# A change to a kernel

A Trainium2 kernel in Tile for eight cores. Each change is traced through the code before it is run; then its result is given, and at the end why.

## The inputs

From the reference program:

~~~python
kernel_name = 'mk_cond_resid_d1_seqx_r2_7c2c72'
_drawn_inputs = setup_float32
def setup_float32(seed: int=0):
    np.random.seed(seed)
    _w = jnp.asarray
    def _rec_inputs():
        import jax
        import jax.numpy as jnp
        _rk = jax.random.key(0)
        x = 7.22e-05 + 1 * jax.random.normal(jax.random.fold_in(_rk, 1), (32, 512, 512), jnp.float32)
        _lenS = 512 - jax.random.randint(jax.random.fold_in(_rk, 7), (32,), 0, max(1, 512 // 4) + 1, jnp.int32)
        _lenS2 = 512 - jax.random.randint(jax.random.fold_in(_rk, 8), (32,), 0, max(1, 512 // 4) + 1, jnp.int32)
        cond_512 = 0.0061147 + 1.02565 * jax.random.normal(jax.random.fold_in(_rk, 11), (32, 256), jnp.float32)
        return (x, cond_512)
    x, cond_512 = _rec_inputs()
    def _L0_cond_setup():
        import jax, jax.numpy as jnp
        import numpy as np
        import math
        HEAD_NUM = 16
        EPS = 1e-08
        def modulated_linear(x, s, aff_w, aff_b, w, b):
            style = s @ aff_w.T + aff_b
            w_mod = w[None, :, :] * style[:, None, :]
            demod = jax.lax.rsqrt(jnp.sum(w_mod * w_mod, axis=2) + EPS)
            w_mod = w_mod * demod[:, :, None]
            return jnp.einsum('bni,boi->bno', x, w_mod) + b
        key = jax.random.key(0)
        ks = jax.random.split(key, 6)
        B, N, F, S = (8, 512, 512, 256)
        return {'x': jax.random.normal(ks[0], (B, N, F), dtype=jnp.float32), 's': jax.random.normal(ks[1], (B, S), dtype=jnp.float32), 'k_aff_w': jax.random.normal(ks[2], (F, S), dtype=jnp.float32) * 0.02, 'k_aff_b': jnp.ones((F,), dtype=jnp.float32), 'k_w': jax.random.normal(ks[3], (F, F), dtype=jnp.float32) * 0.02, 'k_b': jnp.zeros((F,), dtype=jnp.float32), 'o_aff_w': jax.random.normal(ks[4], (F, S), dtype=jnp.float32) * 0.02, 'o_aff_b': jnp.ones((F,), dtype=jnp.float32), 'o_w': jax.random.normal(ks[5], (F, F), dtype=jnp.float32) * 0.02, 'o_b': jnp.zeros((F,), dtype=jnp.float32)}
    _L0_cond_all = _L0_cond_setup()
    _L0_cond_in = {k: v for k, v in _L0_cond_all.items() if k in ('k_aff_w', 'k_aff_b', 'k_w', 'k_b', 'o_aff_w', 'o_aff_b', 'o_w', 'o_b')}
    del _L0_cond_all
    return {'x': x, 'cond_512': cond_512, 'L0_cond_k_aff_w': _L0_cond_in['k_aff_w'], 'L0_cond_k_aff_b': _L0_cond_in['k_aff_b'], 'L0_cond_k_w': _L0_cond_in['k_w'], 'L0_cond_k_b': _L0_cond_in['k_b'], 'L0_cond_o_aff_w': _L0_cond_in['o_aff_w'], 'L0_cond_o_aff_b': _L0_cond_in['o_aff_b'], 'L0_cond_o_w': _L0_cond_in['o_w'], 'L0_cond_o_b': _L0_cond_in['o_b']}
def setup_float32(seed=0):
    import zlib
    import numpy as np
    out = dict(_drawn_inputs(seed))
    spreads = {'L0_cond_k_aff_b': (1.0, 0.2),
     'L0_cond_k_b': (0.0, 0.1),
     'L0_cond_o_aff_b': (1.0, 0.2),
     'L0_cond_o_b': (0.0, 0.1)}
    factors = {}
    for name, (base, spread) in spreads.items():
        noise = np.random.default_rng([zlib.crc32(name.encode()), seed]).standard_normal(out[name].shape)
        drawn = base * np.exp(spread * noise) if base else spread * noise
        out[name] = jnp.asarray(drawn.astype(out[name].dtype))
    for name, factor in factors.items():
        out[name] = (out[name] * factor).astype(out[name].dtype)
    return out
def setup_inputs():
    return {k: jnp.asarray(v).astype(jnp.bfloat16) for k, v in setup_float32(0).items()}
~~~

## The kernel

This version passes the check below.

~~~python
import numpy as np
import ml_dtypes
import concourse.tile as tile
from concourse import mybir, bass
from concourse.kernels.custom_comms.operand import get_peer_info
from concourse.libnrt import ArmIdentity
BF = mybir.dt.bfloat16
F32 = mybir.dt.float32
AL = mybir.AluOpType
AF = mybir.ActivationFunctionType
AX = mybir.AxisListType
ET = mybir.EngineType
CORES = ("core_a", "core_b", "hbm")
NCH = 4
PIECES = [[(0, 0, 512), (1, 0, 512)]] * 3 + [[(0, 0, 256), (1, 0, 256), (0, 256, 512), (1, 256, 512)]]
SCALE = 1.0 / (32.0 ** 0.5)
def input_shard_spec():
    return {"x": (CORES, None, None), "cond_512": (CORES, None)}
def _rank_pa(arm, r):
    base = arm.logical - arm.logical % 8
    for k in range(128):
        a = ArmIdentity(k, n=128)
        if a.logical == base + r:
            return a.pa
def _consts():
    c = np.zeros((128, 304), np.float32)
    c[:, 0:128] = np.eye(128)
    for k in range(128):
        for m in range(128):
            if k // 32 == m // 32:
                c[k, 128 + m] = 1.0 if k % 2 == m % 2 else 2.0 ** 80
        c[k, 256 + k % 32] = 1.0
    for ic in range(4):
        c[ic, 288 + ic * 4:288 + ic * 4 + 4] = 1.0
    return c.astype(ml_dtypes.bfloat16)
def kernel(tc, ins, outs):
    nc = tc.nc
    out = outs[0]
    PE, ACT, DVE, POOL, SP = nc.tensor, nc.scalar, nc.vector, nc.gpsimd, nc.sync
    x = ins["x"]
    of = out[:, :, :]
    cdram = nc.inline_tensor(_consts(), name="kconsts")
    mm = PE.matmul
    with (
        tc.sbuf_pool(name="st", bufs=1) as st,
        tc.sbuf_pool(name="db", bufs=1) as db,
        tc.psum_pool(name="ps", bufs=1) as pp,
    ):
        def bank(k):
            return pp.tile([128, 512], F32, name=f"b{k}", tag=f"b{k}")
        def bank16(k):
            return pp.tile([128, 1024], BF, name=f"h{k}", tag=f"b{k}")
        def two(k):
            return pp.tile([128, 1024], F32, name=f"w{k}", tag=f"w{k}")
        def two16(k):
            return pp.tile([128, 2048], BF, name=f"v{k}", tag=f"w{k}")
        cst = st.tile([128, 304], BF, name="cst")
        identF = st.tile([128, 128], F32, name="identF")
        cond = st.tile([4, 256], BF, name="cond")
        ow = st.tile([128, 4, 512], BF, name="ow")
        kb16 = st.tile([16, 4, 32], BF, name="kb16")
        abk4 = st.tile([4, 128], BF, name="abk4")
        abo4 = st.tile([4, 128], BF, name="abo4")
        obb = st.tile([128, 512], BF, name="obb")
        X = [st.tile([128, 4, 512], BF, name=f"X{i}") for i in range(NCH)]
        Wk = st.tile([128, 4, 4, 512], BF, name="Wk")
        Wo = st.tile([128, 16, 512], BF, name="Wo")
        condT = st.tile([128, 2, 4], BF, name="condT")
        stk = st.tile([128, 4, 4], F32, name="stk")
        sto = st.tile([128, 4, 4], F32, name="sto")
        stk2 = st.tile([128, 4, 4], BF, name="stk2")
        sto2 = st.tile([128, 4, 4], BF, name="sto2")
        sto4 = st.tile([128, 16], F32, name="sto4")
        lnk = st.tile([128, 16], F32, name="lnk")
        lno = st.tile([128, 16], F32, name="lno")
        dmk = st.tile([128, 4, 4], F32, name="dmk")
        dmo = st.tile([128, 4, 4], F32, name="dmo")
        demk = st.tile([128, 16], F32, name="demk")
        kbT = st.tile([128, 16], F32, name="kbT")
        eps = st.tile([128, 1], F32, name="eps")
        junk = st.tile([128, 1], F32, name="junk")
        V = st.tile([128, 16, 4, 33], BF, name="V")
        recv = {}
        for i in range(NCH):
            for k in PIECES[i]:
                recv[i, k] = st.tile([128, 7, 2, k[2] - k[1]], BF, name=f"r{i}_{k[0]}_{k[1]}")
        ident = cst[:, 0:128]
        Lm = cst[:, 128:256]
        Im = cst[:, 256:288]
        ind = cst[0:4, 288:304]
        xT, K, E, att, attT, S, T = {}, {}, {}, {}, {}, {}, {}
        order = [(i, k) for i in range(NCH) for k in PIECES[i]]
        souts = [recv[p][:] for p in order]
        def load():
            affk = T["affk"] = db.tile([128, 4, 256], BF, name="affk", tag="aff")
            kw = T["kw"] = db.tile([128, 4, 512], BF, name="kw", tag="kw")
            ACT.dma_start(out=cst[:], in_=cdram[:, :])
            SP.dma_start(out=cond[:], in_=ins["cond_512"][:, :])
            SP.dma_start(out=affk[:], in_=ins["L0_cond_k_aff_w"][:, :].rearrange("(a p) s -> p a s", p=128))
            ACT.dma_start(out=abk4[:], in_=ins["L0_cond_k_aff_b"][:].rearrange("(a p) -> a p", a=4))
            SP.dma_start(out=kw[:], in_=ins["L0_cond_k_w"][:, :].rearrange("(a p) s -> p a s", p=128))
            loadx(0)
            ACT.dma_start(out=kb16[:], in_=ins["L0_cond_k_b"][:].rearrange("(a p) -> a p", a=16).unsqueeze(1).to_broadcast([16, 4, 32]))
            affo = T["affo"] = db.tile([128, 4, 256], BF, name="affo", tag="affo")
            SP.dma_start(out=affo[:], in_=ins["L0_cond_o_aff_w"][:, :].rearrange("(a p) s -> p a s", p=128))
            loadx(1)
            SP.dma_start(out=abo4[:], in_=ins["L0_cond_o_aff_b"][:].rearrange("(a p) -> a p", a=4))
            SP.dma_start(out=ow[:], in_=ins["L0_cond_o_w"][:, :].rearrange("(a p) s -> p a s", p=128))
            SP.dma_start(out=obb[:], in_=ins["L0_cond_o_b"][:].unsqueeze(0).to_broadcast([128, 512]))
            for i in range(2, NCH):
                loadx(i)
        def loadx(i):
            SP.dma_start(out=X[i][:], in_=x[:, i * 128:(i + 1) * 128, :].rearrange("c n f -> n c f"))
        def do_xb(i):
            POOL.tensor_tensor(X[i][:], X[i][:], obb[:].unsqueeze(1).to_broadcast([128, 4, 512]), AL.add)
        def do_xT(i, ks=(4, 5)):
            xT[i] = db.tile([128, 4, 4, 128], BF, name="xT", tag="xT")
            for hf in range(2):
                b = bank16(ks[hf])
                for j in range(8):
                    ic, c = 2 * hf + j // 4, j % 4
                    PE.transpose(b[:, j * 128:(j + 1) * 128], X[i][:, c, ic * 128:(ic + 1) * 128], ident)
                dst = xT[i][:, 2 * hf:2 * hf + 2, :, :].rearrange("p a c n -> p (a c n)")
                if hf == 0:
                    ACT.copy(dst, b[:])
                else:
                    DVE.tensor_copy(dst, b[:])
        def trans_aff(a, b):
            for sc in range(2):
                for ic in range(4):
                    PE.transpose(b[:, sc * 512 + ic * 128:sc * 512 + ic * 128 + 128], a[:, ic, sc * 128:(sc + 1) * 128], ident)
        def trans_w(w, b):
            for j in range(16):
                ic, oc = j // 4, j % 4
                PE.transpose(b[:, j * 128:(j + 1) * 128], w[:, oc, ic * 128:(ic + 1) * 128], ident)
        def style(sb, ab, affT):
            mm(sb[:, 0:16], ab[:], ind, start=True, stop=False, skip_group_check=True)
            for ic in range(4):
                for sc in range(2):
                    mm(sb[:, ic * 4:ic * 4 + 4], affT[:, sc, ic * 128:(ic + 1) * 128], condT[:, sc, :], start=False, stop=(ic == 3 and sc == 1), skip_group_check=True)
        def demod(b, w2, s2, ln, dm):
            for oc in range(4):
                for ic in range(4):
                    mm(b[:, oc * 4:oc * 4 + 4], w2[:, ic, oc * 128:(oc + 1) * 128], s2[:, ic, :], start=(ic == 0), stop=(ic == 3), skip_group_check=True)
            ACT.activation(ln[:], b[:, 0:16], AF.Ln, bias=eps[:])
            ACT.activation(dm[:].rearrange("p a c -> p (a c)"), ln[:], AF.Exp, scale=-0.5)
        def shuffle(b, src, dst):
            bv = b[:, 0:16].rearrange("p (a e) -> p a e", e=4)
            for e in range(4):
                for c in range(4):
                    mm(bv[32 * c:32 * c + 32, :, e], identF[:, 32 * e:32 * e + 32], src[:, :, c], start=True, stop=True, skip_group_check=True)
            DVE.tensor_copy(dst[:], b[:, 0:16])
        def prep_k():
            affkT = db.tile([128, 2, 512], BF, name="affkT", tag="affT")
            wkT = db.tile([128, 4, 512], BF, name="wkT", tag="E")
            wk2 = T["wk2"] = db.tile([128, 4, 512], BF, name="wk2", tag="att")
            b = bank16(4)
            for sc in range(2):
                PE.transpose(b[:, sc * 4:sc * 4 + 4], cond[:, sc * 128:(sc + 1) * 128], ident[0:4, 0:4])
            DVE.tensor_copy(condT[:].rearrange("p a c -> p (a c)"), b[:, 0:8])
            b = bank16(5)
            trans_aff(T["affk"], b)
            DVE.tensor_copy(affkT[:].rearrange("p a c -> p (a c)"), b[:])
            sb = bank(6)
            style(sb, abk4, affkT)
            w = two16("A")
            trans_w(T["kw"], w)
            DVE.tensor_copy(stk[:].rearrange("p a c -> p (a c)"), sb[:, 0:16])
            DVE.tensor_tensor(stk2[:], stk[:], stk[:], AL.mult)
            for hf in range(2):
                ACT.copy(wkT[:, 2 * hf:2 * hf + 2, :].rearrange("p a n -> p (a n)"), w[:, hf * 1024:(hf + 1) * 1024])
            for ic in range(4):
                for c in range(4):
                    if c == 3:
                        POOL.tensor_scalar(Wk[:, ic, c, :], wkT[:, ic, :], stk[:, ic, c:c + 1], None, op0=AL.mult)
                    else:
                        DVE.tensor_scalar(Wk[:, ic, c, :], wkT[:, ic, :], stk[:, ic, c:c + 1], None, op0=AL.mult)
            do_xT(0)
            for hf in range(2):
                ACT.activation(wk2[:, 2 * hf:2 * hf + 2, :].rearrange("p a n -> p (a n)"), w[:, hf * 1024:(hf + 1) * 1024], AF.Square)
        def prep_k2():
            b = bank(7)
            demod(b, T["wk2"], stk2, lnk, dmk)
            b = bank(6)
            mm(b[:, 0:16], kb16[:].rearrange("p a b -> p (a b)"), ident[0:16, 0:16], start=True, stop=True)
            DVE.tensor_copy(kbT[:], b[:, 0:16])
        def prep_o1():
            affoT = db.tile([128, 2, 512], BF, name="affoT", tag="affT")
            wo2 = T["wo2"] = db.tile([128, 4, 512], BF, name="wo2", tag="kw")
            b = bank16(4)
            trans_aff(T["affo"], b)
            DVE.tensor_copy(affoT[:].rearrange("p a c -> p (a c)"), b[:])
            for hf in range(2):
                b = bank16(5 + hf)
                for j in range(8):
                    ic, oc = 2 * hf + j // 4, j % 4
                    PE.transpose(b[:, j * 128:(j + 1) * 128], ow[:, oc, ic * 128:(ic + 1) * 128], ident)
                ACT.activation(wo2[:, 2 * hf:2 * hf + 2, :].rearrange("p a n -> p (a n)"), b[:], AF.Square)
            sb = bank(7)
            style(sb, abo4, affoT)
            DVE.tensor_copy(sto[:].rearrange("p a c -> p (a c)"), sb[:, 0:16])
            DVE.tensor_tensor(sto2[:], sto[:], sto[:], AL.mult)
        def prep_o2():
            dg = T["dg"] = db.tile([128, 4, 4, 128], BF, name="dg", tag="attT")
            b = bank(4)
            demod(b, T["wo2"], sto2, lno, dmo)
            b = bank(5)
            shuffle(b, sto, sto4)
            for oc in range(4):
                for c in range(4):
                    POOL.tensor_scalar(dg[:, oc, c, :], ident, dmo[:, oc, c:c + 1], None, op0=AL.mult)
        def prep_o3(hs):
            dg = T["dg"]
            for h in hs:
                b = bank(4 + h % 4)
                for oc in range(4):
                    for c in range(4):
                        mm(b[32 * c:32 * c + 32, oc * 128:(oc + 1) * 128], ow[:, oc, h * 32:h * 32 + 32], dg[:, oc, c, :], start=True, stop=True, skip_group_check=True)
                if h % 2:
                    DVE.tensor_scalar(Wo[:, h, :], b[:], sto4[:, h:h + 1], None, op0=AL.mult)
                else:
                    ACT.activation(Wo[:, h, :], b[:], AF.Copy, scale=sto4[:, h:h + 1])
        def do_kx(i, g, k, mid=None):
            if g == 0:
                K[i] = db.tile([128, 16, 4, 16, 2], BF, name="K", tag="K")
            b = bank(k)
            for hh in range(4):
                h = 4 * g + hh
                for ic in range(4):
                    for c in range(4):
                        mm(b[32 * c:32 * c + 32, hh * 128:hh * 128 + 128], Wk[:, ic, c, h * 32:h * 32 + 32], xT[i][:, ic, c, :], start=(ic == 0), stop=(ic == 3), skip_group_check=True)
            T["kxb", g] = b
        def kx_evac(i, g):
            b = T["kxb", g]
            for hh in range(4):
                h = 4 * g + hh
                ACT.activation(K[i][:, :, :, h, :].rearrange("p e q t -> p t q e"), b[:, hh * 128:hh * 128 + 128].rearrange("p (t q e) -> p t q e", q=4, t=2), AF.Identity, bias=kbT[:, h:h + 1], scale=demk[:, h:h + 1])
        def do_V(i):
            for hf in range(2):
                b = bank16(6 + hf)
                for j in range(8):
                    p = hf * 8 + j
                    PE.transpose(b[:, j * 128:(j + 1) * 128], K[i][:, p, :, :, :].rearrange("p q h t -> p (q h t)"), ident)
                ACT.copy(V[:, hf * 8:hf * 8 + 8, :, 0:32], b[:].rearrange("p (a c d) -> p a c d", a=8, c=4))
        def do_S(i, cp):
            b = S[i, cp] = two("AB"[cp])
            for cc_ in range(2):
                c = 2 * cp + cc_
                for p in range(16):
                    for q in range(4):
                        a = K[i][32 * c:32 * c + 32, p, q, :, :]
                        mm(b[32 * q:32 * q + 32, cc_ * 512 + p * 32:cc_ * 512 + p * 32 + 32], a.rearrange("p h t -> p (h t)"), a.rearrange("p h t -> p t h"), start=(p == 0), stop=False, skip_group_check=True)
            mx = db.tile([128, 32, 2], F32, name="mx", tag="mx", bufs=2)
            DVE.tensor_reduce(mx[:], b[:].rearrange("p (a t j) -> p a t j", a=32, t=2), AX.X, AL.max, negate=True)
            nm = db.tile([128, 32, 2], BF, name="nm", tag="nm", bufs=2)
            DVE.tensor_scalar(nm[:], mx[:], -1e-20, None, op0=AL.min)
            D = S[i, cp, "D"] = db.tile([128, 32, 16, 2], BF, name="D", tag="D", bufs=2)
            DVE.tensor_tensor(D[:], nm[:].unsqueeze(2).to_broadcast([128, 32, 16, 2]),
                              Im.rearrange("p (h t) -> p h t", t=2).unsqueeze(1).to_broadcast([128, 32, 16, 2]), AL.mult)
        def do_D(i, c):
            b = S[i, c // 2][:, (c % 2) * 512:(c % 2) * 512 + 512]
            D = S[i, c // 2, "D"][:, (c % 2) * 16:(c % 2) * 16 + 16, :, :]
            mm(b, Lm, D.rearrange("p a h t -> p a t h"), start=False, stop=True, skip_group_check=True)
            if c == 0:
                E[i] = db.tile([128, 4, 512], BF, name="E", tag="E")
            ACT.activation(E[i][:, c, :], b, AF.Exp, scale=SCALE)
        def do_AV(i, q):
            if q == 0:
                att[i] = db.tile([128, 4, 8, 32, 2], BF, name="att", tag="att")
                attT[i] = db.tile([128, 16, 2, 4, 16], BF, name="attT", tag="attT")
            b = two("AB"[q % 2])
            for p in range(16):
                o = (p // 8) * 512 + (p % 8) * 33
                for c in range(4):
                    mm(b[32 * c:32 * c + 32, o:o + 33], E[i][32 * q:32 * q + 32, c, p * 32:p * 32 + 32], V[32 * q:32 * q + 32, p, c, :], start=True, stop=True, skip_group_check=True)
            rz = db.tile([128, 2, 8], F32, name="rz", tag="rz", bufs=2)
            bv = b[:].rearrange("p (f x) -> p f x", f=2)[:, :, 0:264].rearrange("p f (a d) -> p f a d", d=33)
            DVE.reciprocal(rz[:], bv[:, :, :, 32])
            for f in range(2):
                DVE.tensor_tensor(att[i][:, q, f * 4:f * 4 + 4, :, :].rearrange("p a d b -> p a b d"),
                                  bv[:, f, :, 0:32].rearrange("p (a b) d -> p a b d", b=2),
                                  rz[:, f, :].rearrange("p (a b) -> p a b", b=2).unsqueeze(3).to_broadcast([128, 4, 2, 32]), AL.mult)
            dst = attT[i][:].rearrange("p h t q e -> p (h t q e)").bitcast(F32).rearrange("p (h t q e) -> p q e t h", h=16, t=2, q=4)[:, q]
            DVE.transpose(dst, att[i][:, q].rearrange("p a d b -> p (a d b)").bitcast(F32))
        def O_part(i, hs, bs, o0, o1):
            for h in hs:
                for c in range(4):
                    lhs = attT[i][32 * c:32 * c + 32, h, :, :, :].rearrange("p t q e -> p (t q e)")
                    mm(bs[c][:, 0:o1 - o0], lhs, Wo[32 * c:32 * c + 32, h, o0:o1], start=(h == 0), stop=(h == 15))
        def Y(i, c0, c1, o0, o1):
            if i < NCH - 1:
                return X[i][:, c0:c1, o0:o1]
            if "Y" not in T:
                T["Y"] = db.tile([128, 2, 4, 256], BF, name="Y", tag="K")
            return T["Y"][:, o0 // 256, c0:c1, :]
        def O_evac(i, bs, o0, o1, cs):
            for c in cs:
                DVE.tensor_tensor(Y(i, c, c + 1, o0, o1)[:, 0], bs[c][:, 0:o1 - o0], X[i][:, c, o0:o1], AL.add)
        def send(cc, i, ks):
            for arm in tc.SwitchCoreId([ET.Pool, ET.SP], n=128):
                me = arm.logical % 8
                for k in ks:
                    src = Y(i, 2 * k[0], 2 * k[0] + 2, k[1], k[2])
                    sm = cc.sems[order.index((i, k))]
                    if me:
                        info = get_peer_info(arm.pa, _rank_pa(arm, 0))
                        cc.remote_dma(recv[i, k][:, me - 1], src, remote_sem=sm, pid=info.peer_pid,
                                      routing_id=info.peer_routing_id, dma_engine_mask=info.peer_dma_mask,
                                      local_sem=cc.sems[len(order)])
                        if (i, k) == order[-1]:
                            n = bin(info.peer_dma_mask).count("1")
                            cc.wait_inc(cc.sems[len(order)], n * len(order), acquire_for_writing=[X[j][:] for j in range(NCH - 1)] + [T["Y"][:]], block_collective=True)
                    else:
                        if (i, k) == order[0]:
                            cc.wait_entry_barrier(synchronizes=[recv[order[0]][:]])
                        dst = of[:, i * 128:(i + 1) * 128, k[1]:k[2]].rearrange("(r c) n f -> n r c f", c=4)
                        SP.dma_start(out=dst[:, 0, 2 * k[0]:2 * k[0] + 2, :], in_=src)
                        tot = sum(bin(get_peer_info(_rank_pa(arm, r), arm.pa).peer_dma_mask).count("1") for r in range(1, 8))
                        cc.wait_inc(sm, tot, acquire=[recv[i, k][:]])
                        for c in range(2):
                            SP.dma_start(out=dst[:, 1:8, 2 * k[0] + c, :], in_=recv[i, k][:, :, c, :])
        with tc.collective(replica_groups=[list(range(8))], shared_outs=souts, sems=len(order) + 1) as cc:
            with tc.manual_schedule(engines={ET.PE, ET.Activation, ET.DVE, ET.Pool, ET.SP}):
                DVE.memset(junk[:], 1.0)
                load()
                ACT.activation(junk[:], junk[:], AF.Ln)
                POOL.memset(eps[:], 1e-8)
                POOL.memset(V[:, :, :, 32:33], 1.0)
                POOL.tensor_copy(identF[:], ident)
                prep_k()
                prep_k2()
                do_kx(0, 0, 4)
                shuffle(bank(7), dmk, demk)
                kx_evac(0, 0)
                for g in range(1, 4):
                    do_kx(0, g, 4 + g)
                    kx_evac(0, g)
                do_xb(0)
                do_xT(1)
                prep_o1()
                for i in range(NCH):
                    nx = i + 1 < NCH
                    do_S(i, 0)
                    if i == 0:
                        prep_o2()
                    do_V(i)
                    do_S(i, 1)
                    if nx:
                        do_xb(i + 1)
                    bs = None if i == 0 else [bank(4 + c) for c in range(4)]
                    for c in range(4):
                        if i:
                            O_part(i - 1, range(4 * c, 4 * c + 4), bs, 0, 512)
                        else:
                            prep_o3(range(4 * c, 4 * c + 4))
                        do_D(i, c)
                    if i:
                        O_evac(i - 1, bs, 0, 512, range(4))
                        send(cc, i - 1, PIECES[i - 1])
                    for q in range(4):
                        do_AV(i, q)
                        if nx:
                            do_kx(i + 1, q, 4 + q)
                            kx_evac(i + 1, q)
                    if i + 2 < NCH:
                        do_xT(i + 2)
                i = NCH - 1
                for half in range(2):
                    if half == 0:
                        bs = [bank(4 + c) for c in range(4)]
                    else:
                        wa, wb = two("A"), two("B")
                        bs = [wa[:, 0:512], wa[:, 512:1024], wb[:, 0:512], wb[:, 512:1024]]
                    O_part(i, range(16), bs, half * 256, half * 256 + 256)
                    for cp in range(2):
                        O_evac(i, bs, half * 256, half * 256 + 256, (2 * cp, 2 * cp + 1))
                        send(cc, i, [(cp, half * 256, half * 256 + 256)])
~~~

## The check

Each version is built for the chip and then run in the instruction-level simulator with its race detector on. The run must end, and the outputs must be finite and agree with the reference within bounds. A version can fail by a data race, a semaphore race, a deadlock, NaN or inf, wrong values, a read of memory that it has not written, or a refusal by the build. The simulator fills memory that was never written with NaN and refuses most reads of bytes that still belong to an earlier tile. Tile gives a tile its slot at its first write; tiles of one tag take their slots in the order in which the code first writes them, while other ready work may be reordered; a deadlock over slots is found when the kernel is built. The race detector takes semaphore waits and drains, with what follows from them, as order. Queue order serves between TensorE's matmuls and transposes, except in the row-tile case below; on another engine it does not order a compute instruction's write after an earlier compute instruction's read, whatever the distance. It also counts as data races, when nothing orders them, two engines on one PSUM bank and 32-partition quadrant, reads included; two matmuls from different row tiles of one tiling mode into one bank and quadrant; and two Pool instructions in which different Q7 cores both read or both write the same 16 partitions, the cores being counted from each operand's start partition. A wait on an engine's compute instruction covers its earlier compute instructions. Most reads of SBUF or PSUM bytes last written under another tensor's name are refused, padding included.

## Change 1, to the kernel above

~~~diff
--- before.py
+++ after.py
@@ -23,13 +23,15 @@
         if a.logical == base + r:
             return a.pa
 def _consts():
-    c = np.zeros((128, 304), np.float32)
+    c = np.zeros((128, 308), np.float32)
     c[:, 0:128] = np.eye(128)
     for k in range(128):
         for m in range(128):
             if k // 32 == m // 32:
                 c[k, 128 + m] = 1.0 if k % 2 == m % 2 else 2.0 ** 80
         c[k, 256 + k % 32] = 1.0
+    for k in range(128):
+        c[k, 304 + (k // 32) % 2] = 1.0
     for ic in range(4):
         c[ic, 288 + ic * 4:288 + ic * 4 + 4] = 1.0
     return c.astype(ml_dtypes.bfloat16)
@@ -54,32 +56,27 @@
             return pp.tile([128, 1024], F32, name=f"w{k}", tag=f"w{k}")
         def two16(k):
             return pp.tile([128, 2048], BF, name=f"v{k}", tag=f"w{k}")
-        cst = st.tile([128, 304], BF, name="cst")
+        cst = st.tile([128, 308], BF, name="cst")
         identF = st.tile([128, 128], F32, name="identF")
         cond = st.tile([4, 256], BF, name="cond")
-        ow = st.tile([128, 4, 512], BF, name="ow")
         kb16 = st.tile([16, 4, 32], BF, name="kb16")
         abk4 = st.tile([4, 128], BF, name="abk4")
         abo4 = st.tile([4, 128], BF, name="abo4")
         obb = st.tile([128, 512], BF, name="obb")
-        X = [st.tile([128, 4, 512], BF, name=f"X{i}") for i in range(NCH)]
+        X = [st.tile([128, 4, 512], BF, name=f"X{i}") for i in range(2)] + [None, None]
+        mk = st.tile([128, 2], F32, name="mk")
         Wk = st.tile([128, 4, 4, 512], BF, name="Wk")
         Wo = st.tile([128, 16, 512], BF, name="Wo")
         condT = st.tile([128, 2, 4], BF, name="condT")
         stk = st.tile([128, 4, 4], F32, name="stk")
         sto = st.tile([128, 4, 4], F32, name="sto")
         stk2 = st.tile([128, 4, 4], BF, name="stk2")
-        sto2 = st.tile([128, 4, 4], BF, name="sto2")
-        sto4 = st.tile([128, 16], F32, name="sto4")
         lnk = st.tile([128, 16], F32, name="lnk")
-        lno = st.tile([128, 16], F32, name="lno")
         dmk = st.tile([128, 4, 4], F32, name="dmk")
-        dmo = st.tile([128, 4, 4], F32, name="dmo")
         demk = st.tile([128, 16], F32, name="demk")
         kbT = st.tile([128, 16], F32, name="kbT")
         eps = st.tile([128, 1], F32, name="eps")
-        junk = st.tile([128, 1], F32, name="junk")
-        V = st.tile([128, 16, 4, 33], BF, name="V")
+        V2 = st.tile([128, 16, 4, 2, 33], BF, name="V2")
         recv = {}
         for i in range(NCH):
             for k in PIECES[i]:
@@ -92,13 +89,15 @@
         order = [(i, k) for i in range(NCH) for k in PIECES[i]]
         souts = [recv[p][:] for p in order]
         def load():
-            affk = T["affk"] = db.tile([128, 4, 256], BF, name="affk", tag="aff")
-            kw = T["kw"] = db.tile([128, 4, 512], BF, name="kw", tag="kw")
+            pk = T["pk"] = db.tile([128, 4096], BF, name="pk", tag="K2")
+            kw = T["kw"] = pk[:, 0:2048].rearrange("p (a s) -> p a s", a=4)
+            affk = T["affk"] = pk[:, 2048:3072].rearrange("p (a s) -> p a s", a=4)
+            ow = T["ow"] = db.tile([128, 4, 512], BF, name="ow", tag="X2")
             ACT.dma_start(out=cst[:], in_=cdram[:, :])
             SP.dma_start(out=cond[:], in_=ins["cond_512"][:, :])
-            SP.dma_start(out=affk[:], in_=ins["L0_cond_k_aff_w"][:, :].rearrange("(a p) s -> p a s", p=128))
+            SP.dma_start(out=affk, in_=ins["L0_cond_k_aff_w"][:, :].rearrange("(a p) s -> p a s", p=128))
             ACT.dma_start(out=abk4[:], in_=ins["L0_cond_k_aff_b"][:].rearrange("(a p) -> a p", a=4))
-            SP.dma_start(out=kw[:], in_=ins["L0_cond_k_w"][:, :].rearrange("(a p) s -> p a s", p=128))
+            SP.dma_start(out=kw, in_=ins["L0_cond_k_w"][:, :].rearrange("(a p) s -> p a s", p=128))
             loadx(0)
             ACT.dma_start(out=kb16[:], in_=ins["L0_cond_k_b"][:].rearrange("(a p) -> a p", a=16).unsqueeze(1).to_broadcast([16, 4, 32]))
             affo = T["affo"] = db.tile([128, 4, 256], BF, name="affo", tag="affo")
@@ -107,9 +106,9 @@
             SP.dma_start(out=abo4[:], in_=ins["L0_cond_o_aff_b"][:].rearrange("(a p) -> a p", a=4))
             SP.dma_start(out=ow[:], in_=ins["L0_cond_o_w"][:, :].rearrange("(a p) s -> p a s", p=128))
             SP.dma_start(out=obb[:], in_=ins["L0_cond_o_b"][:].unsqueeze(0).to_broadcast([128, 512]))
-            for i in range(2, NCH):
-                loadx(i)
         def loadx(i):
+            if X[i] is None:
+                X[i] = db.tile([128, 4, 512], BF, name=f"X{i}", tag=f"X{i}")
             SP.dma_start(out=X[i][:], in_=x[:, i * 128:(i + 1) * 128, :].rearrange("c n f -> n c f"))
         def do_xb(i):
             POOL.tensor_tensor(X[i][:], X[i][:], obb[:].unsqueeze(1).to_broadcast([128, 4, 512]), AL.add)
@@ -151,7 +150,7 @@
                     mm(bv[32 * c:32 * c + 32, :, e], identF[:, 32 * e:32 * e + 32], src[:, :, c], start=True, stop=True, skip_group_check=True)
             DVE.tensor_copy(dst[:], b[:, 0:16])
         def prep_k():
-            affkT = db.tile([128, 2, 512], BF, name="affkT", tag="affT")
+            affkT = T["pk"][:, 3072:4096].rearrange("p (a c) -> p a c", a=2)
             wkT = db.tile([128, 4, 512], BF, name="wkT", tag="E")
             wk2 = T["wk2"] = db.tile([128, 4, 512], BF, name="wk2", tag="att")
             b = bank16(4)
@@ -160,7 +159,7 @@
             DVE.tensor_copy(condT[:].rearrange("p a c -> p (a c)"), b[:, 0:8])
             b = bank16(5)
             trans_aff(T["affk"], b)
-            DVE.tensor_copy(affkT[:].rearrange("p a c -> p (a c)"), b[:])
+            DVE.tensor_copy(T["pk"][:, 3072:4096], b[:])
             sb = bank(6)
             style(sb, abk4, affkT)
             w = two16("A")
@@ -185,41 +184,50 @@
             mm(b[:, 0:16], kb16[:].rearrange("p a b -> p (a b)"), ident[0:16, 0:16], start=True, stop=True)
             DVE.tensor_copy(kbT[:], b[:, 0:16])
         def prep_o1():
-            affoT = db.tile([128, 2, 512], BF, name="affoT", tag="affT")
-            wo2 = T["wo2"] = db.tile([128, 4, 512], BF, name="wo2", tag="kw")
+            ow = T["ow"]
+            tq = db.tile([128, 2048], BF, name="tq", tag="attT")
+            affoT = tq[:, 0:1024].rearrange("p (a c) -> p a c", a=2)
+            ld = T["ld"] = tq[:, 1024:2048].bitcast(F32)
+            wo2 = T["wo2"] = db.tile([128, 4, 512], BF, name="wo2", tag="att")
+            woT = T["woT"] = db.tile([128, 4, 512], BF, name="woT", tag="X3")
             b = bank16(4)
             trans_aff(T["affo"], b)
-            DVE.tensor_copy(affoT[:].rearrange("p a c -> p (a c)"), b[:])
+            DVE.tensor_copy(tq[:, 0:1024], b[:])
             for hf in range(2):
                 b = bank16(5 + hf)
                 for j in range(8):
                     ic, oc = 2 * hf + j // 4, j % 4
                     PE.transpose(b[:, j * 128:(j + 1) * 128], ow[:, oc, ic * 128:(ic + 1) * 128], ident)
                 ACT.activation(wo2[:, 2 * hf:2 * hf + 2, :].rearrange("p a n -> p (a n)"), b[:], AF.Square)
+                DVE.tensor_copy(woT[:, 2 * hf:2 * hf + 2, :].rearrange("p a n -> p (a n)"), b[:])
             sb = bank(7)
             style(sb, abo4, affoT)
+            sto2 = T["sto2"] = db.tile([128, 4, 128], BF, name="sto2", tag="affo")
             DVE.tensor_copy(sto[:].rearrange("p a c -> p (a c)"), sb[:, 0:16])
-            DVE.tensor_tensor(sto2[:], sto[:], sto[:], AL.mult)
+            ACT.activation(sto2[:].rearrange("p a (c r) -> p (a c) r", r=32), sb[:, 0:16].unsqueeze(2).to_broadcast([128, 16, 32]), AF.Square)
+            loadx(2)
         def prep_o2():
-            dg = T["dg"] = db.tile([128, 4, 4, 128], BF, name="dg", tag="attT")
+            ld, wo2, sto2 = T["ld"], T["wo2"], T["sto2"]
             b = bank(4)
-            demod(b, T["wo2"], sto2, lno, dmo)
-            b = bank(5)
-            shuffle(b, sto, sto4)
-            for oc in range(4):
-                for c in range(4):
-                    POOL.tensor_scalar(dg[:, oc, c, :], ident, dmo[:, oc, c:c + 1], None, op0=AL.mult)
+            for ic in range(4):
+                mm(b[:], sto2[:, ic, :], wo2[:, ic, :], start=(ic == 0), stop=(ic == 3))
+            ACT.activation(ld, b[:], AF.Ln, bias=eps[:])
+            ACT.activation(ld, ld, AF.Exp, scale=-0.5)
+            R = T["R"] = db.tile([128, 4, 4, 4, 32], BF, name="R", tag="att")
+            for ic in range(4):
+                (POOL if ic % 2 else DVE).tensor_tensor(
+                    R[:, ic], ident.rearrange("p (e d) -> p e d", e=4).unsqueeze(2).to_broadcast([128, 4, 4, 32]),
+                    sto[:, ic, :].unsqueeze(1).unsqueeze(3).to_broadcast([128, 4, 4, 32]), AL.mult)
         def prep_o3(hs):
-            dg = T["dg"]
+            ld, R, woT = T["ld"], T["R"], T["woT"]
             for h in hs:
                 b = bank(4 + h % 4)
-                for oc in range(4):
-                    for c in range(4):
-                        mm(b[32 * c:32 * c + 32, oc * 128:(oc + 1) * 128], ow[:, oc, h * 32:h * 32 + 32], dg[:, oc, c, :], start=True, stop=True, skip_group_check=True)
-                if h % 2:
-                    DVE.tensor_scalar(Wo[:, h, :], b[:], sto4[:, h:h + 1], None, op0=AL.mult)
+                mm(b[:], R[:, h // 4, h % 4].rearrange("p c d -> p (c d)"), woT[:, h // 4, :], start=True, stop=True)
+                if h % 3 == 1:
+                    ACT.copy(Wo[:, h, :], b[:])
+                    POOL.tensor_tensor(Wo[:, h, :], Wo[:, h, :], ld, AL.mult)
                 else:
-                    ACT.activation(Wo[:, h, :], b[:], AF.Copy, scale=sto4[:, h:h + 1])
+                    DVE.tensor_tensor(Wo[:, h, :], b[:], ld, AL.mult)
         def do_kx(i, g, k, mid=None):
             if g == 0:
                 K[i] = db.tile([128, 16, 4, 16, 2], BF, name="K", tag="K")
@@ -235,21 +243,25 @@
             for hh in range(4):
                 h = 4 * g + hh
                 ACT.activation(K[i][:, :, :, h, :].rearrange("p e q t -> p t q e"), b[:, hh * 128:hh * 128 + 128].rearrange("p (t q e) -> p t q e", q=4, t=2), AF.Identity, bias=kbT[:, h:h + 1], scale=demk[:, h:h + 1])
+        def do_K2(i, hf):
+            if hf == 0:
+                T["K2"] = db.tile([128, 64, 2, 32], BF, name="K2", tag="K2")
+            for x_ in range(2):
+                DVE.tensor_scalar(T["K2"][:, hf * 32:hf * 32 + 32, x_, :], K[i][:, hf * 8:hf * 8 + 8].rearrange("p a q h t -> p (a q) (h t)"), mk[:, x_:x_ + 1], None, op0=AL.mult)
         def do_V(i):
             for hf in range(2):
                 b = bank16(6 + hf)
                 for j in range(8):
-                    p = hf * 8 + j
-                    PE.transpose(b[:, j * 128:(j + 1) * 128], K[i][:, p, :, :, :].rearrange("p q h t -> p (q h t)"), ident)
-                ACT.copy(V[:, hf * 8:hf * 8 + 8, :, 0:32], b[:].rearrange("p (a c d) -> p a c d", a=8, c=4))
+                    PE.transpose(b[:, j * 128:(j + 1) * 128], K[i][:, hf * 8 + j].rearrange("p q h t -> p (q h t)"), ident)
+                for x_ in range(2):
+                    ACT.activation(V2[:, hf * 8:hf * 8 + 8, :, x_, 0:32], b[:].rearrange("p (a c d) -> p a c d", a=8, c=4), AF.Copy, scale=mk[:, x_:x_ + 1])
         def do_S(i, cp):
             b = S[i, cp] = two("AB"[cp])
-            for cc_ in range(2):
-                c = 2 * cp + cc_
-                for p in range(16):
-                    for q in range(4):
-                        a = K[i][32 * c:32 * c + 32, p, q, :, :]
-                        mm(b[32 * q:32 * q + 32, cc_ * 512 + p * 32:cc_ * 512 + p * 32 + 32], a.rearrange("p h t -> p (h t)"), a.rearrange("p h t -> p t h"), start=(p == 0), stop=False, skip_group_check=True)
+            for p in range(16):
+                for q in range(4):
+                    m = p * 4 + q
+                    mm(b[32 * q:32 * q + 32, p * 64:p * 64 + 64], K[i][64 * cp:64 * cp + 64, p, q].rearrange("p h t -> p (h t)"),
+                       T["K2"][64 * cp:64 * cp + 64, m].rearrange("p x (h t) -> p x t h", t=2), start=(p % 8 == 0), stop=False, skip_group_check=True)
             mx = db.tile([128, 32, 2], F32, name="mx", tag="mx", bufs=2)
             DVE.tensor_reduce(mx[:], b[:].rearrange("p (a t j) -> p a t j", a=32, t=2), AX.X, AL.max, negate=True)
             nm = db.tile([128, 32, 2], BF, name="nm", tag="nm", bufs=2)
@@ -258,34 +270,38 @@
             DVE.tensor_tensor(D[:], nm[:].unsqueeze(2).to_broadcast([128, 32, 16, 2]),
                               Im.rearrange("p (h t) -> p h t", t=2).unsqueeze(1).to_broadcast([128, 32, 16, 2]), AL.mult)
         def do_D(i, c):
-            b = S[i, c // 2][:, (c % 2) * 512:(c % 2) * 512 + 512]
-            D = S[i, c // 2, "D"][:, (c % 2) * 16:(c % 2) * 16 + 16, :, :]
+            cp, f = c // 2, c % 2
+            b = S[i, cp][:, f * 512:f * 512 + 512]
+            D = S[i, cp, "D"][:, f * 16:f * 16 + 16, :, :]
             mm(b, Lm, D.rearrange("p a h t -> p a t h"), start=False, stop=True, skip_group_check=True)
             if c == 0:
-                E[i] = db.tile([128, 4, 512], BF, name="E", tag="E")
-            ACT.activation(E[i][:, c, :], b, AF.Exp, scale=SCALE)
-        def do_AV(i, q):
-            if q == 0:
-                att[i] = db.tile([128, 4, 8, 32, 2], BF, name="att", tag="att")
-                attT[i] = db.tile([128, 16, 2, 4, 16], BF, name="attT", tag="attT")
-            b = two("AB"[q % 2])
-            for p in range(16):
-                o = (p // 8) * 512 + (p % 8) * 33
-                for c in range(4):
-                    mm(b[32 * c:32 * c + 32, o:o + 33], E[i][32 * q:32 * q + 32, c, p * 32:p * 32 + 32], V[32 * q:32 * q + 32, p, c, :], start=True, stop=True, skip_group_check=True)
+                E[i] = db.tile([128, 2, 16, 2, 32], BF, name="E", tag="E")
+            ACT.activation(E[i][:, cp, f * 8:f * 8 + 8].rearrange("p a x m -> p (a x m)"), b, AF.Exp, scale=SCALE)
+        def do_AV(i, u):
+            hf, qp = u // 2, u % 2
+            if u == 0:
+                att[i] = db.tile([128, 4, 2, 2, 2, 32, 2], BF, name="att", tag="att")
+                attT[i] = db.tile([128, 16, 2, 64], BF, name="attT", tag="attT")
+            b = two("AB"[u % 2])
+            bv = b[:].rearrange("p (f y) -> p f y", f=2)[:, :, 0:264].rearrange("p f (x e d) -> p f x e d", x=2, d=33)
+            for f in range(2):
+                for e in range(4):
+                    p = hf * 8 + f * 4 + e
+                    for c in range(4):
+                        mm(bv[32 * c:32 * c + 32, f, :, e, :], E[i][64 * qp:64 * qp + 64, c // 2, p, c % 2, :], V2[64 * qp:64 * qp + 64, p, c, :, :], start=True, stop=True, skip_group_check=True)
+            bz = bv.rearrange("p f x e d -> p f (x e) d")
             rz = db.tile([128, 2, 8], F32, name="rz", tag="rz", bufs=2)
-            bv = b[:].rearrange("p (f x) -> p f x", f=2)[:, :, 0:264].rearrange("p f (a d) -> p f a d", d=33)
-            DVE.reciprocal(rz[:], bv[:, :, :, 32])
+            DVE.reciprocal(rz[:], bz[:, :, :, 32])
             for f in range(2):
-                DVE.tensor_tensor(att[i][:, q, f * 4:f * 4 + 4, :, :].rearrange("p a d b -> p a b d"),
-                                  bv[:, f, :, 0:32].rearrange("p (a b) d -> p a b d", b=2),
-                                  rz[:, f, :].rearrange("p (a b) -> p a b", b=2).unsqueeze(3).to_broadcast([128, 4, 2, 32]), AL.mult)
-            dst = attT[i][:].rearrange("p h t q e -> p (h t q e)").bitcast(F32).rearrange("p (h t q e) -> p q e t h", h=16, t=2, q=4)[:, q]
-            DVE.transpose(dst, att[i][:, q].rearrange("p a d b -> p (a d b)").bitcast(F32))
+                DVE.tensor_tensor(att[i][:, u, :, f].rearrange("p x a d b -> p x a b d"),
+                                  bz[:, f, :, 0:32].rearrange("p (x a b) d -> p x a b d", b=2, x=2),
+                                  rz[:, f, :].rearrange("p (x a b) -> p x a b", b=2, x=2).unsqueeze(4).to_broadcast([128, 2, 2, 2, 32]), AL.mult)
+            dst = attT[i][:].rearrange("p h t m -> p (h t m)").bitcast(F32).rearrange("p (h t qp x hf k) -> p hf qp x k t h", h=16, t=2, qp=2, x=2, hf=2)[:, hf, qp]
+            DVE.transpose(dst, att[i][:, u].rearrange("p x f a d b -> p (x f a d b)").bitcast(F32))
         def O_part(i, hs, bs, o0, o1):
             for h in hs:
                 for c in range(4):
-                    lhs = attT[i][32 * c:32 * c + 32, h, :, :, :].rearrange("p t q e -> p (t q e)")
+                    lhs = attT[i][32 * c:32 * c + 32, h].rearrange("p t m -> p (t m)")
                     mm(bs[c][:, 0:o1 - o0], lhs, Wo[32 * c:32 * c + 32, h, o0:o1], start=(h == 0), stop=(h == 15))
         def Y(i, c0, c1, o0, o1):
             if i < NCH - 1:
@@ -321,11 +337,12 @@
                             SP.dma_start(out=dst[:, 1:8, 2 * k[0] + c, :], in_=recv[i, k][:, :, c, :])
         with tc.collective(replica_groups=[list(range(8))], shared_outs=souts, sems=len(order) + 1) as cc:
             with tc.manual_schedule(engines={ET.PE, ET.Activation, ET.DVE, ET.Pool, ET.SP}):
-                DVE.memset(junk[:], 1.0)
+                ACT.preload_act_table_set("natural_log_exp_and_others")
                 load()
-                ACT.activation(junk[:], junk[:], AF.Ln)
                 POOL.memset(eps[:], 1e-8)
-                POOL.memset(V[:, :, :, 32:33], 1.0)
+                POOL.tensor_copy(mk[:], cst[:, 304:306])
+                for x_ in range(2):
+                    POOL.tensor_copy(V2[:, :, :, x_, 32], mk[:, x_:x_ + 1].unsqueeze(2).to_broadcast([128, 16, 4]))
                 POOL.tensor_copy(identF[:], ident)
                 prep_k()
                 prep_k2()
@@ -340,6 +357,8 @@
                 prep_o1()
                 for i in range(NCH):
                     nx = i + 1 < NCH
+                    do_K2(i, 0)
+                    do_K2(i, 1)
                     do_S(i, 0)
                     if i == 0:
                         prep_o2()
@@ -354,6 +373,8 @@
                         else:
                             prep_o3(range(4 * c, 4 * c + 4))
                         do_D(i, c)
+                    if i == 0:
+                        loadx(3)
                     if i:
                         O_evac(i - 1, bs, 0, 512, range(4))
                         send(cc, i - 1, PIECES[i - 1])
~~~

### Trace

1. Hunks, in order.
- `_consts`/`cst`: 304 to 308 columns; 304 and 305 hold parity masks of `k // 32`.
- Static tiles: `ow`, `X[2]`, `X[3]`, `sto2`, `sto4`, `lno`, `dmo`, `junk` and `V` go; `mk` and `V2` (two masked copies) come.
- `load`: `kw`, `affk` and `affkT` become slices of `pk` (tag `K2`); `ow` takes tag `X2`; `loadx` allocates lazily.
- `prep_o1`: `tq` (tag `attT`), `wo2` (`att`), `woT` (`X3`), `sto2` (`affo`), and `loadx(2)`.
- `prep_o2`/`prep_o3`: `ld`, `R` (`att`) and full-array matmuls into banks 4 to 7.
- `do_K2`, `do_V`, `do_S`, `do_D`: 64-row contraction with masks; `E` has a new layout.
- `do_AV`, `O_part`: new `att`/`attT` layouts, with four visits `u = (hf, qp)`.
- Main: table preload, `mk` and mask columns in `V2`, `do_K2` calls, `loadx(3)`.

2. Does SBUF still hold everything? With 32-byte padding, small constants through `obb` take 3456 bytes, `X0`/`X1` 8192, `mk` 32, `Wk` and `Wo` 32768, small statistics 480, `V2` 8448, and `recv` 114688: 168064. Rotating tags: `K2` 8192, `X2` and `X3` 8192, `affo` 2048, `K`, `E`, `att`, `attT`, `xT` 20480, `mx` 512, `nm` 256, `D` 4096, `rz` 128: 43904. The total is 211968 bytes against about 208 KiB. The earlier version sums to 212032, so usage falls by 64 bytes.

3. Do the shared tags deadlock or expose stale bytes? `X2`: `ow` is last read by the PE transposes in `prep_o1`; `loadx(2)` follows them there. `X3`: `woT` is last read by `prep_o3(range(12, 16))`; `loadx(3)` follows that loop. `K2`: `pk` is last read in `prep_k`, before `do_K2(0, 0)`. `att`: `wk2` (read in `prep_k2`), `wo2`, `R`, `att[0]` each start after the last read of the one before. `attT`: `ld` is last read in `prep_o3`, before `do_AV(0, 0)`. `affo`: `trans_aff` reads it before `sto2` is written. None needs a later instruction to free its slot, and every reader uses the current tile's view.

4. Are the masks right? `mk[k, x]` is 1 where `(k // 32) % 2 == x`. K partitions are `32*c + d`, so `K2[..., x, :]` keeps c of parity x. With rows `64*cp`, only `c = 2*cp + x` survives. `do_K2` index `hf*32 + a*4 + q` equals `p*4 + q`: p=0,q=0 gives 0; p=8,q=0 gives 32; p=15,q=3 gives 63. V partitions are `32*q + (h t)`, so `V2[..., x, :]` keeps `q = 2*qp + x`; its column 32 carries the same mask, so each denominator sums 32 keys.

5. PSUM in `do_S`: p=0 starts bank 0 at column 0, p=7 ends at 512, p=8 starts bank 1, p=15 ends at 1024. `start=(p % 8 == 0)` fires once per bank and quadrant, since q selects the quadrant. The Trainium skill's PSUM page makes `first_mm` clear a bank over written quadrants, so no other group loses bits. All matmuls of one `cp` sit in one 64-row tile. `do_D` adds with bits set over every column; its 16 `a` values are (8 p, 2 x), which matches.

6. `do_AV` rows and banks: `u=0` uses tile A with rows 0-63; `u=1` tile B with rows 64-127; `u=2` A again after DVE reads; `u=3` B. One tile sees one row tile. Columns `x*132 + e*33` reach 264 within each bank f, and the reads cover exactly these.

7. `prep_o2`/`prep_o3` algebra: stationary `sto2[:, ic, :]` repeats each c 32 times, so `ld[32*c + r, o]` is the wanted demodulation. For h=5, ic=1 and e=1: `R` selects input `32 + d` times `sto[.., 1, c]`, and the product with `woT[:, 1, :]` gives row `32*c + d`. Pool reads only SBUF (`Wo`, `ld`, `ident`, `sto`), so PSUM is respected. `R` operands have three free dims (e, c, d).

8. Are the operands of the changed normalisation legal? The line writes `att[i][:, u, :, f].rearrange("p x a d b -> p x a b d")` with `DVE.tensor_tensor`. In `[128, 4, 2, 2, 2, 32, 2]` the element strides are x 256, f 128, a 64, d 2, b 1. Fixing u and f leaves x (256, count 2), a (64, count 2), b (1, count 2), d (2, count 32). Can x and a merge? That needs 256 = 2*64 = 128, which is false. Neither a with b nor b with d merges in this order. Four step/count pairs remain beside the partition.

9. The Trainium skill's page on DVE scalar operands names this instruction's layout `s3s3d3_tt`, "three 3-D patterns". Does the partition count among the three? The SBUF page puts partitions in a start address and one channel count, with only step/count pairs as dims, so three free dims are available. The old output was a (64), b (1), d (2): exactly three, with `f` looped outside. `D` has (a, h, t), also three. The new write for each of `f = 0, 1` needs four. Inputs are lighter: `bz[:, f, :, 0:32]` merges x, a, b at step 33, and `rz` merges likewise, so only the output exceeds.

10. Could the builder reorder? Iterating as (x, a, d, b) would fit, as a, d, b are contiguous for 128 elements, but the code hands over (x, a, b, d), and nothing printed reorders or splits it. The builder's own handling is not shown.

11. The transpose destination also has four free dims, x (8), k (1), t (32), h (64) in fp32 units. It is a one-input instruction, and the SBUF page gives operands a 4-D layout; its limit for this opcode is not stated. The mapping is right: k = `f*2 + a`, so m = `q*16 + p` as before.

12. Remaining places. `ACT.preload_act_table_set(...)` is a builder call whose definition is left out; the set has Exp and Ln, and Copy-type fillers sit in every set. `mk` waits for the `cst` load through its tile. The Pool mask writes at column 32 and ACT writes at 0:32 are disjoint bytes. SP issues `loadx(2)` and `loadx(3)` before the reads in `do_xT(2)` and `do_xT(3)`. The send order and semaphore counts are untouched.

13. Weighing: slots, masks, PSUM bits, ordering and layout algebra hold. The one definite conflict is the four-dimensional output of `tensor_tensor` in `do_AV` against an instruction holding three 3-D patterns. It would be met while building, before any data moves, so a refusal by the build is the forecast; the residual doubt is whether the builder reorders or splits the pattern.

Verdict before the run: the build refuses it (chance of passing: 40 in 100).

### Result

The version passed the check.

## Why change 1 passed

A near version was refused by the build:

~~~text
AssertionError: matmul: the stationary operand (lhsT) lowers to [[2048, 128], [512, 2], [128, 2], [1, 32]], which must be a [K, M] pattern with exactly one free dimension (got 4 dims including the partition dim); slice or rearrange lhsT so its free dims merge (the compiler back end: "RHS AP can only have one free dimension")
~~~

From that version to this one (the hunks that bear on the fault; 3 others are left out):

~~~diff
--- before.py
+++ after.py
@@ -231,5 +231,5 @@
         def do_kx(i, g, k, mid=None):
             if g == 0:
-                K[i] = db.tile([128, 64, 16, 2], BF, name="K", tag="K")
+                K[i] = db.tile([128, 16, 4, 16, 2], BF, name="K", tag="K")
             b = bank(k)
             for hh in range(4):
@@ -243,18 +243,15 @@
             for hh in range(4):
                 h = 4 * g + hh
-                ACT.activation(K[i][:, :, h, :].rearrange("p m t -> p t m"), b[:, hh * 128:hh * 128 + 128].rearrange("p (t m) -> p t m", t=2), AF.Identity, bias=kbT[:, h:h + 1], scale=demk[:, h:h + 1])
-        def kv(i):
-            return K[i][:].rearrange("p (hf qp f x e) h t -> p hf qp f x e h t", hf=2, qp=2, f=2, x=2)
+                ACT.activation(K[i][:, :, :, h, :].rearrange("p e q t -> p t q e"), b[:, hh * 128:hh * 128 + 128].rearrange("p (t q e) -> p t q e", q=4, t=2), AF.Identity, bias=kbT[:, h:h + 1], scale=demk[:, h:h + 1])
         def do_K2(i, hf):
             if hf == 0:
                 T["K2"] = db.tile([128, 64, 2, 32], BF, name="K2", tag="K2")
             for x_ in range(2):
-                DVE.tensor_scalar(T["K2"][:, hf * 32:hf * 32 + 32, x_, :], K[i][:, hf * 32:hf * 32 + 32].rearrange("p m h t -> p m (h t)"), mk[:, x_:x_ + 1], None, op0=AL.mult)
+                DVE.tensor_scalar(T["K2"][:, hf * 32:hf * 32 + 32, x_, :], K[i][:, hf * 8:hf * 8 + 8].rearrange("p a q h t -> p (a q) (h t)"), mk[:, x_:x_ + 1], None, op0=AL.mult)
         def do_V(i):
-            k = kv(i)
             for hf in range(2):
                 b = bank16(6 + hf)
                 for j in range(8):
-                    PE.transpose(b[:, j * 128:(j + 1) * 128], k[:, hf, :, j // 4, :, j % 4, :, :].rearrange("p a x h t -> p a x (h t)"), ident)
+                    PE.transpose(b[:, j * 128:(j + 1) * 128], K[i][:, hf * 8 + j].rearrange("p q h t -> p (q h t)"), ident)
                 for x_ in range(2):
                     ACT.activation(V2[:, hf * 8:hf * 8 + 8, :, x_, 0:32], b[:].rearrange("p (a c d) -> p a c d", a=8, c=4), AF.Copy, scale=mk[:, x_:x_ + 1])
~~~

It passes because every stationary operand lowers to one free dimension. The tightest case is `do_V`: `PE.transpose` takes its data as the matmul's stationary operand.

`K[i]` is `[128, 16, 4, 16, 2]`, with element steps p 128, q 32, h 2, t 1. `K[i][:, hf * 8 + j].rearrange("p q h t -> p (q h t)")` is therefore one contiguous run of 128.

The near version laid `K` out as `[128, 64, 16, 2]` and gathered the four q windows with `k[:, hf, :, j // 4, :, j % 4, :, :]`. There qp steps 16*32 = 512, x steps 4*32 = 128 and (h t) is 32 contiguous elements. Nothing merges, which is exactly the printed `[512, 2], [128, 2], [1, 32]`, and the build refused it. The deciding rule, one free dimension for lhsT, comes from that message.

The other stationary reads comply too: `K[i][64 * cp:64 * cp + 64, p, q]` is 32 contiguous elements, the `E` slice 32, `attT[i][32 * c:32 * c + 32, h]` 128, and each `R` and `sto2` slice 128.

Space holds as well: the recount gives 211968 bytes of about 208 KiB. The simulator pass settles nothing about the chip; a chip run is not run.

The trace in hindsight. Step 9 went wrong. It read `s3s3d3_tt` ("three 3-D patterns") as the only layout of `DVE.tensor_tensor`, and so refused the write `att[i][:, u, :, f].rearrange("p x a d b -> p x a b d")`. Its count of four unmerged free dims is right: 256, 64, 1, 2. But the scalar-operand page says only that this layout has no immediates; it neither ties it to every `tensor_tensor` nor sets a limit. The SBUF page, cited in the same step, speaks of a 4-D layout of step/count pairs, which the four dims fit, and the build accepted the line as written.

Step 13 then called this a definite conflict, although step 10 had left the builder's handling open. Step 4 gave the V partitions as `32*q + (h t)` but did not count the free dims of the transpose's stationary operand, the place that had been refused. The strides of `K[i]` show one run of 128. The byte sums of step 2 recount correctly.

To carry over. When a layout change feeds a PE transpose or a matmul's stationary operand, multiply out the strides and check that the free dims merge into one. Do not turn a layout name on one page into a dimension limit for a DVE instruction that the page does not tie to it.
